# A change to a kernel

A Trainium2 kernel in raw Bass. Each change is traced through the code before it is run; then its result is given, and at the end why.

## The inputs

The reference program's inputs, by name, type and shape:

~~~text
x: float32 [16, 256, 128]
ctx_768: float32 [16, 64, 96]
mask_1x1xSxS2_bk0: bool [1, 1, 256, 64]
g_xattn: float32 [4]
g_ffn: float32 [4]
L0_xattn_Wq: float32 [128, 512]
L0_xattn_Wk: float32 [96, 512]
L0_xattn_Wv: float32 [96, 512]
L0_xattn_Wo: float32 [512, 128]
L0_xattn_bo: float32 [128]
L0_ffn_gate_w: float32 [8, 128]
L0_ffn_down_w: float32 [8, 64, 128]
L0_ffn_down_b: float32 [8, 64]
L0_ffn_up_w: float32 [8, 128, 64]
L0_ffn_up_b: float32 [8, 128]
L1_xattn_wq: float32 [128, 128]
L1_xattn_bq: float32 [128]
L1_xattn_wk: float32 [96, 128]
L1_xattn_bk: float32 [128]
L1_xattn_wv: float32 [96, 128]
L1_xattn_bv: float32 [128]
L1_xattn_wo: float32 [128, 128]
L1_xattn_bo: float32 [128]
L1_ffn_router_w: float32 [128, 8]
L1_ffn_router_b: float32 [8]
L1_ffn_we_gate: float32 [8, 128, 128]
L1_ffn_we_up: float32 [8, 128, 128]
L1_ffn_we_down: float32 [8, 128, 128]
L2_xattn_Wq: float32 [128, 1024]
L2_xattn_Wk: float32 [96, 1024]
L2_xattn_Wv: float32 [96, 1024]
L2_xattn_Wo: float32 [1024, 128]
L2_xattn_bo: float32 [128]
L2_ffn_gate_w: float32 [8, 128]
L2_ffn_gate_bias: float32 [8]
L2_ffn_w1: float32 [8, 128, 128]
L2_ffn_w3: float32 [8, 128, 128]
L2_ffn_w2: float32 [8, 128, 128]
L2_ffn_sw1: float32 [256, 128]
L2_ffn_sw3: float32 [256, 128]
L2_ffn_sw2: float32 [128, 256]
L3_xattn_ln_gamma: float32 [128]
L3_xattn_ln_beta: float32 [128]
L3_xattn_Wq: float32 [128, 1024]
L3_xattn_Wkv: float32 [96, 2048]
L3_xattn_Wo: float32 [1024, 128]
L3_xattn_bo: float32 [128]
L3_ffn_clip_x: float32 [1]
L3_ffn_clip_down: float32 [1]
L3_ffn_w_gate: float32 [352, 128]
L3_ffn_w_up: float32 [352, 128]
L3_ffn_w_down: float32 [128, 352]
~~~

## The kernel

This version passes the check below. Parts that the changes do not touch are left out, as marked.

~~~python
from collections import namedtuple
from contextlib import ExitStack
import concourse.bass as bass
from concourse import mybir
F32 = mybir.dt.float32
BF16 = mybir.dt.bfloat16
F32R = mybir.dt.float32r
U8 = mybir.dt.uint8
I32 = mybir.dt.int32
ALU = mybir.AluOpType
ACT = mybir.ActivationFunctionType
AX = mybir.AxisListType
ds = bass.ds
P = 128
BATCHES = 16
SEQ = 256
D = 128
KEYS = 64
DC = 96
TILES = BATCHES * SEQ // P
BANK = 512
# ... lines 22 to 24 left out
BN = 64
# ... lines 26 to 32 left out
        self.l, self.H, self.dh, self.K, self.scale = l, H, dh, K, dh ** -0.5
        self.C = H // 2
        self.halves = H * KEYS // BANK
        self.tile0 = TILES * l
        self.half0 = TILES * sum(b.halves for b in before)
        self.fill0 = BATCHES * sum(b.halves for b in before)
        self.small = dh < KEYS
        self.gfill0 = BATCHES * sum(b.halves for b in before if not b.small)
        self.mn0 = sum(b.H // 8 for b in before)
        self.md0 = sum(b.H // 8 for b in before if not b.small)
ATTN = []
# ... lines 44 to 53 left out
RG = 8
SLOT = 2 * P
# ... lines 56 to 62 stand in the diff
POS_OPS = 5
PICKED = {1: 8, 2: 2}
# ... lines 65 to 93 left out
class Signals:
    def __init__(self, sem):
        self.x_loaded = sem("x_loaded")
        self.small_loaded = sem("small_loaded")
# ... lines 98 to 100 left out
        self.attn_w_loaded = sem("attn_w_loaded")
# ... lines 102 to 112 left out
        self.mn_done = sem("mn_done")
# ... lines 114 to 120 stand in the diff
        self.q1_evac = sem("q1_evac")
# ... lines 122 to 125 left out
        self.add_row_made = sem("add_row_made")
# ... lines 127 to 132 left out
        self.xT_evac = sem("xT_evac")
        self.scores_done = sem("scores_done")
        self.max_done = sem("max_done")
        self.sub_done = sem("sub_done")
# ... lines 137 to 141 left out
        self.turned_evac = sem("turned_evac")
        self.out_done = sem("out_done")
        self.x_done = sem("x_done")
# ... lines 145 to 148 left out
        self.xT2_evac = sem("xT2_evac")
        self.ctx_b_done = sem("ctx_b_done")
        self.g_done = sem("g_done")
        self.g_evac = sem("g_evac")
        self.v_done = sem("v_done")
        self.v_evac = sem("v_evac")
# ... lines 155 to 170 left out
        self.router_evac = sem("router_evac")
# ... lines 172 to 175 left out
        self.rank_evac = sem("rank_evac")
# ... lines 177 to 244 left out
def is_tile(n):
    return not isinstance(n, int) or 0 <= n < TILES
def ranked(l, t):
    k, u = (t - 12) // RG, (t - 12) % RG
    return k if u == RANK_PHASE[l] and 0 <= k < 3 else None
def is_pair(n):
    return not isinstance(n, int) or 0 <= n < BATCHES // 2
def is_batch(b):
    return not isinstance(b, int) or 0 <= b < BATCHES
def done(eng, sem, n):
    if not isinstance(n, int) or n >= 0:
        eng.wait_ge(sem, n + 1)
# ... lines 257 to 262 left out
def flamingo_program(nc, io):
    with ExitStack() as ctx:
        def sb(name, shape, dt=F32):
            return ctx.enter_context(nc.sbuf_tensor(name, shape, dt))
        def ps(name, shape, dt=F32):
            return ctx.enter_context(nc.psum_tensor(name, shape, dt))
        def sem(name):
            return ctx.enter_context(nc.semaphore(name))
        S = [ps("S0", [P, 1024]), ps("S1", [P, 1024])]
        PT = ps("PT", [P, 1024])
        GV = ps("GV", [P, BANK])
        OX = ps("OX", [P, BANK])
# ... lines 275 to 281 stand in the diff
        ctxT = sb("ctxT", [P, BATCHES * KEYS])
        arena = sb("arena", [P, 12288])
        probs = arena[:, 0:4096].rearrange("p (n c) -> p n c", n=4)
        G = arena[:, 4096:8192].rearrange("p (n c) -> p n c", n=4)
        V = arena[:, 8192:10240].rearrange("p (n c) -> p n c", n=2)
# ... lines 287 to 290 left out
        wo_in = sb("wo_in", [P, 1024])
        hid3 = arena[:, :].rearrange("p (c t) -> p c t", c=3)
        M = sb("M", [P, 16, D])
        N = sb("N", [P, 16, D])
        ctx_b = sb("ctx_b", [P, 2, KEYS])
        ident = sb("ident", [P, P])
        ident_bf = sb("ident_bf", [P, P], BF16)
        ones = sb("ones", [P, P])
# ... lines 299 to 301 left out
        tg = sb("tg", [P, 8])
        bo_in = sb("bo_in", [P, 4, D])
        add_row = sb("add_row", [P, D])
        ln_g = sb("ln_g", [P, 1])
        ln_b = sb("ln_b", [P, 1])
        bq_in = sb("bq_in", [P, 1])
# ... lines 308 to 317 stand in the diff
        mask_f = sb("mask_f", [P, 2, KEYS])
# ... lines 319 to 324 left out
        xT = sb("xT", [P, 2, P])
        stats2 = sb("stats2", [P, 4, 6])
        xn2 = sb("xn2", [P, 2, D])
        nmax = sb("nmax", [P, 2, 16])
        zsum = sb("zsum", [P, 2, 16])
        zinv = sb("zinv", [P, 2, 16])
        pT = sb("pT", [P, 2, 1024])
        wd_all = sb("wd_all", [P, EXPERTS * BN])
        qT = wd_all[:, 0:2 * P].rearrange("p (a t) -> p a t", a=2)
# ... lines 334 to 431 left out
        def _(sp):
            def load(dst, src, sm):
                sp.dma_start(dst, src).then_inc(sm, 16)
# ... lines 435 to 442 stand in the diff
                    sp.dma_start(wq_in[:, 0:w], io["L1_xattn_wq"]).then_inc(s.attn_w_loaded, 16)
                    sp.dma_start(wk_in[0:DC, 0:w], io["L1_xattn_wk"]).then_inc(s.attn_w_loaded, 16)
                else:
# ... lines 446 to 456 stand in the diff
            load(gates_in[:, 4:8], io["g_ffn"].partition_broadcast(P), s.gates_loaded)
            load(clip_in[:, 0:1], io["L3_ffn_clip_x"].partition_broadcast(P), s.gates_loaded)
            load(clip_in[:, 1:2], io["L3_ffn_clip_down"].partition_broadcast(P), s.gates_loaded)
            load(bo_in[:, 0, :], io["L0_xattn_bo"].partition_broadcast(P), s.gates_loaded)
            for q in range(4):
                load(x[:, 8 * q:8 * q + 8, :], x_tok[:, 8 * q:8 * q + 8, :], s.x_loaded if q else s.x0_loaded)
            for l in range(1, 4):
                load(bo_in[:, l, :], io[f"L{l}_xattn_bo"].partition_broadcast(P), s.small_loaded)
# ... lines 465 to 471 stand in the diff
            load(mask_in[:, :, :], io["mask_1x1xSxS2_bk0"].rearrange("a b (h p) k -> p (a b h) k", p=P), s.small_loaded)
            sp.wait_ge(s.consts2, 4)
            load(wd_all[:, :], io["L0_down_T"], s.f0_loaded)
# ... lines 475 to 484 left out
            zeros = q_in[:, :, :, :].rearrange("p a c d -> p (a c d)")
# ... lines 486 to 507 left out
            def slots(l):
# ... lines 509 to 514 left out
                for j in range(SLOTS):
                    J = SLOTS * (l - 1) + j
                    sp.wait_ge(s.slot_y, J + 1)
                    sp.dma_start(sorted_rows(y_sorted, store_at, j), ys[:, J % Y_RING, :, :]).then_inc(s.y_stored[J % Y_RING], 16)
# ... lines 519 to 523 left out
            for g in range(GROUPS):
                n = 4 * group_at(3, g)
                sp.wait_ge(s.y_done, g + 1)
# ... lines 527 to 533 stand in the diff
            pool.memset(ones[:, :], 1.0).then_inc(s.consts_made, 1)
# ... lines 535 to 538 left out
            pool.memset(hmask[:, :], 1.0).then_inc(s.consts_made, 1)
# ... lines 540 to 594 left out
            def attention(a):
                def deviations(t, r):
# ... lines 597 to 608 left out
                    else:
# ... lines 610 to 613 left out
                        pool.wait_ge(s.rstd_step, NORM_STEPS * 3 + min(t + 5, TILES) + max(t, 0))
                    pool.tensor_tensor(inverse[:, r, kinds, 1], inverse[:, r, kinds, 0], neg_half[:, :].to_broadcast(wide), ALU.pow).then_inc(s.rstd_done, 1)
                def step(t, r, i, between=None):
                    T = a.tile0 + t
                    b = 2 * i + (r + 3) // 2
                    if r % 2 == 1 and is_batch(b):
# ... lines 620 to 630 stand in the diff
                            last_rows_stored(a.l - 1)
# ... lines 632 to 651 left out
                    if chunks and 0 <= t + 2 < chunks:
                        n = t + 2
                        cols = slice(256 * n, 256 * n + 256)
# ... lines 655 to 715 left out
            for b in range(0, BATCHES, 2):
                pool.load(picked, picks0[0:1, b:b + 2, :].rearrange("p b k -> p (b k)"))
                for n in range(4):
                    e = pool.snap(picked[n], min_val=0, max_val=EXPERTS - 1)
                    ins = pool.tensor_copy(wd_sel[:, b + n // 2, BN * (n % 2):BN * (n % 2) + BN], wd_all[:, ds(e * BN, BN)])
# ... lines 721 to 727 stand in the diff
            for v in range(8):
# ... lines 729 to 762 left out
        def _(act):
# ... lines 764 to 766 left out
            def gates():
                act.wait_ge(s.gates_loaded, GATES)
                act.activation(tg[:, :], gates_in[:, :], ACT.Tanh).then_inc(s.tg_made, 1)
                act.activation(sig[:, :], clip_in[:, :], ACT.Exp, scale=-1.0).then_inc(s.sig_exp, 1)
                act.wait_ge(s.tg_made, 1)
            def prep(a, between=None):
                K = a.K
                if between:
                    between()
# ... lines 776 to 782 stand in the diff
                        ins.then_inc(sm, 1)
# ... lines 784 to 797 stand in the diff
                    return
# ... lines 799 to 810 left out
            def attention(a):
                routed, rt0 = a.l in (1, 2), TILES * (a.l - 1)
                def step(t, r, i, between=None):
# ... lines 814 to 821 stand in the diff
                        pr = probs[:, (r + 1) % 4, 0:a.H * KEYS]
# ... lines 823 to 848 left out
                    def filled(k):
                        if r % 2 == 1:
# ... lines 851 to 855 left out
                            if a.l in (2, 3) and pair == 1 and kk == 0:
                                for J in range(SLOTS * (a.l - 1) - Y_RING, SLOTS * (a.l - 1)):
                                    act.wait_ge(s.y_stored[J % Y_RING], 16 * (J // Y_RING + 1))
                            dst = G[:, ds(2 * (pair % 2), 2), 256 * kk:256 * kk + 256]
                            act.activation(dst.rearrange("p b (h k) -> p h b k", h=4), GV[:, :].rearrange("p (h b k) -> p h b k", h=4, b=2),
                                           ACT.Copy).then_inc(s.g_evac, 1)
                            return
# ... lines 863 to 879 stand in the diff
                        done(act, s.q1_done, t + 3)
                        done(act, s.scores_done, a.tile0 + t + 1)
                        act.activation(qT[:, (r + 3) % 2, :], GV[:, 0:P], ACT.Identity, scale=a.scale, bias=bq_scaled[:, :]).then_inc(s.q1_evac, 1)
# ... lines 883 to 888 stand in the diff
            prep(ATTN[0], gates)
# ... lines 890 to 902 left out
            def gelu(b):
                done(act, s.up0_done, b)
                done(act, s.down0_done, b - 4)
                act.activation(h0[:, b % 4, :], S[b // 2 % 2][:, BANK * (b % 2):BANK * (b % 2) + SEQ], ACT.Gelu,
                               bias=w0col[:, 1, b:b + 1]).then_inc(s.act0_done, 1)
# ... lines 908 to 912 left out
                    gelu(b)
# ... lines 914 to 920 stand in the diff
                                         ACT.Copy if out is M else ACT.Identity, scale=scale)
                ins.then_inc(sm, 1)
            def moe(l, step):
                def one(d):
                    done(act, s.gu_done, d.k)
                    done(act, s.hid_done, d.k - 2)
                    act.activation(silu[:, d.k % 2, :], S[0][:, BANK * (d.k % 2):BANK * (d.k % 2) + BANK], ACT.Silu).then_inc(s.silu_done, 1)
# ... lines 928 to 969 left out
            def gate3(g):
                act.activation(xnT[:, ds(g * BANK, BANK)], xnT[:, ds(g * BANK, BANK)], ACT.Identity,
                               scale=sx[:, 1:2], bias=magic[:, :]).then_inc(s.x_scaled, 1)
            def integers_x(g):
# ... lines 974 to 977 left out
                act.activation(xq[:, ds(g, 1), :].rearrange("p a t -> p (a t)"), xnT[:, ds(g * BANK, BANK)], ACT.Identity,
                               bias=neg_magic[:, :]).then_inc(s.xq_made, 1)
# ... lines 980 to 1004 left out
            def integers_h(g):
# ... lines 1006 to 1008 left out
                act.activation(hq[:, g % 2, :, :], hid3[:, :, g * BANK:(g + 1) * BANK], ACT.Identity, bias=neg_magic[:, :]).then_inc(s.hq_made, 1)
# ... lines 1010 to 1015 left out
        @block.vector
# ... lines 1017 to 1033 stand in the diff
                routed = a.l in (1, 2)
                def normalised(n, slot):
                    return token_rows[a.l][:, n, 0:D] if routed and n < SPARSE else xn2[:, slot, :]
                def tokens(n):
                    return x[:, ds(tile(a.l, n), 1), :].rearrange("p a d -> p (a d)")
                def step(t, r, i, between=None):
                    def second_norm():
                        if is_tile(t - 2):
                            T, q = a.tile0 + t - 2, (r + 3) % 4
# ... lines 1043 to 1046 left out
                    def first_norm():
                        n = t + 4
                        if is_tile(n):
                            T = a.tile0 + n
                            dve.wait_ge(s.rstd_done, NORM_STEPS * a.l + t + 5)
# ... lines 1052 to 1061 stand in the diff
                            dve.tensor_tensor(xt, OX[:, 2 * P:3 * P], xt, ALU.add).then_inc(s.x_done, 1)
                    if is_tile(t + 4):
# ... lines 1064 to 1066 left out
                    if is_tile(t - 1):
                        dve.wait_ge(s.x_done, a.tile0 + t)
# ... lines 1069 to 1074 left out
                    if is_tile(t - 1):
                        dve.bn_stats(stats2[:, (r + 3) % 4, :], xt).then_inc(s.stats2_done, 1)
                    if is_tile(t + 4):
                        dve.wait_ge(s.stats_done, a.tile0 + t + 5)
                    if is_tile(t - 1):
                        dve.wait_ge(s.stats2_done, a.tile0 + t)
                    n = t + 2
# ... lines 1082 to 1089 stand in the diff
                        dve.bn_aggr(moments[:, r, 1, :], stats2[:, (r + 3) % 4, :]).then_inc(s.mv2_done, 1)
                    if is_tile(n):
                        dve.wait_ge(s.max_done, T + 1)
                        done(dve, s.turned, a.half0 + a.halves * (n - 4) + a.halves - 1)
                        dve.tensor_tensor(probs[:, j, 0:W].rearrange("p (h k) -> p h k", h=H), sc,
                                          nmax[:, p, 0:H].unsqueeze(2).to_broadcast([P, H, KEYS]), ALU.add).then_inc(s.sub_done, 1)
# ... lines 1096 to 1098 left out
                    if is_tile(n):
                        T, p, j = a.tile0 + n, (r + 1) % 2, (r + 1) % 4
# ... lines 1101 to 1413 left out
            def up_weights(b):
                if b % 2 == 0:
                    dve.load(picked, picks0[0:1, b:b + 2, :].rearrange("p b k -> p (b k)"))
                for k in range(2):
                    rows = slice(BN * k, BN * k + BN)
# ... lines 1419 to 1421 left out
            def add0(b):
                done(dve, s.down0_done, b)
                xb = x[:, 2 * b:2 * b + 2, :].rearrange("p t d -> p (t d)")
# ... lines 1425 to 1431 stand in the diff
                    if b + 3 < BATCHES:
# ... lines 1433 to 1677 left out
        def _(pe):
            def mm(out, lhsT, rhs, start=True, stop=True):
                return pe.matmul(out, lhsT, rhs, start=start, stop=stop)
# ... lines 1681 to 1692 left out
            def prep(a):
                K = a.K
                pe.wait_ge(s.attn_w_loaded, W_LOADS[a.l])
                if a.l == 0:
                    pe.wait_ge(s.ctxT_evac, 2)
                for q in range(a.H // 8):
                    heads = [(h, slice(P * (h // 2 % 4), P * (h // 2 % 4) + P), slice(64 * (h % 2), 64 * (h % 2) + 64))
                             for h in range(8 * q, 8 * q + 8)]
                    for h, cols, rows in heads:
                        c = h // 2
                        ins = mm(m_banks[q][h % 2][0:K, cols], wk_in[rows, c * K:c * K + K], wq_in[rows, c * P:c * P + P])
                    ins.then_inc(s.m_done, 1)
                    for h, cols, rows in heads:
                        c = h // 2
                        ins = mm(n_banks[q][h % 2][0:K, cols], wv_in[rows, c * K:c * K + K], wo_in[rows, c * P:c * P + P])
                    ins.then_inc(s.mn_done, 1)
                if a.l == 0:
                    keep_busy(WARM_MN, S[0])
                pe.wait_ge(s.m_evac, a.mn0 + a.H // 8)
                pe.wait_ge(s.n_evac, a.mn0 + a.H // 8)
            def fold(a, n):
                q, K = n // 2, a.K
# ... lines 1715 to 1722 left out
                for h in range(8 * q, 8 * q + 8):
                    c, rows = h // 2, slice(64 * (h % 2), 64 * (h % 2) + 64)
# ... lines 1725 to 1728 left out
            def rank(l, k):
# ... lines 1730 to 1737 left out
                mm(out, ones[0:1, :], base_row[:, :, :], start=False).then_inc(s.rank_done, 1)
            def keys1():
                K = DC + 1
# ... lines 1741 to 1755 stand in the diff
                def step(t, r, i, between=None):
                    n = t + 2
                    if is_tile(n):
                        T, p = a.tile0 + n, r % 2
                        gb = 2 * i + (r + 2) // 2
                        pe.wait_ge(s.xT_evac, T + 1)
                        done(pe, s.sub_done, T - 2)
                        if a.small:
                            pe.wait_ge(s.q1_evac, n + 1)
                            pe.wait_ge(s.kbd_made, gb + 1)
                        else:
                            pair = i + (r + 2) // 4
                            pe.wait_ge(s.g_evac, a.gfill0 + 2 * a.halves * pair + 2 * a.halves)
                            gs = ds(2 * (pair % 2) + ((r + 2) // 2) % 2, 1)
                        for k in range(a.halves):
                            o = S[p][:, BANK * k:BANK * k + BANK]
                            cols = slice(BANK * k, BANK * k + BANK)
                            if a.small:
                                rows = slice(64 * k, 64 * k + 64)
                                ins = mm(o, qT[rows, p, :], G[rows, ((r + 2) // 2) % 2, 0:BANK])
                            else:
                                ins = mm(o, xT[:, p, :], G[:, gs, cols].rearrange("p a c -> p (a c)"), stop=a.l != 3)
                            if a.l == 3:
# ... lines 1779 to 1785 stand in the diff
                                done(pe, s.xT_evac, a.tile0 + min(t + 2, TILES - 1))
                                done(pe, s.xT2_evac, a.tile0 + max(min(t - 4, TILES - 1), -1))
                                if routed:
                                    done(pe, s.router_evac, rt0 + max(t - 5, -1))
                                if routed and ranked(a.l, t - 1) is not None:
                                    pe.wait_ge(s.rank_evac, 3 * (a.l - 1) + ranked(a.l, t - 1) + 1)
                        else:
                            pe.wait_ge(s.x_done, a.tile0 + t)
# ... lines 1794 to 1806 left out
                    if is_tile(t + 3):
                        pe.wait_ge(s.xn_done, a.tile0 + t + 4)
                        pe.transpose(OX[:, 0:P], xn[:, (r + 3) % 2, :], ident[:, :]).then_inc(s.xT_done, 1)
                    if is_tile(t - 3):
# ... lines 1811 to 1816 stand in the diff
                            if a.small or not is_pair(pair):
                                return
                            if k == 0:
                                done(pe, s.v_evac, a.fill0 + a.halves * (2 * i + (r + 3) // 2) - 1)
                                if isinstance(t, int) and t == FIRST + 2:
                                    done(pe, s.g_evac, a.gfill0 + kk - 1)
                                if a.l == 0:
                                    pe.wait_ge(s.ctxT_evac, 2)
                            else:
                                done(pe, s.g_evac, a.gfill0 + 2 * a.halves * pair + kk - 1)
                            for h in range(4):
                                ins = mm(GV[:, P * h:P * h + P], M[0:K, 4 * kk + h, :], ctxT[0:K, ds(group_at(a.l, pair) * P, P)])
                            ins.then_inc(s.g_done, 1)
                        else:
                            b = 2 * i + (r + 2) // 2
                            if not is_batch(b):
                                return
                            par = ((r + 2) // 2) % 2
# ... lines 1835 to 1853 stand in the diff
                        done(pe, s.turned_evac, a.half0 + a.halves * (t - 1) + k)
# ... lines 1855 to 1858 left out
                    def output():
                        vb = 2 * i + r // 2
                        pe.wait_ge(s.v_evac, a.fill0 + a.halves * vb + a.halves)
                        if is_tile(t + 3):
                            pe.wait_ge(s.xT_evac, a.tile0 + t + 4)
                        if is_tile(t - 3):
                            pe.wait_ge(s.xT2_evac, a.tile0 + t - 2)
                        if routed and is_tile(t - 4):
                            pe.wait_ge(s.router_evac, rt0 + t - 3)
                        if routed and ranked(a.l, t) is not None:
                            pe.wait_ge(s.rank_evac, 3 * (a.l - 1) + ranked(a.l, t) + 1)
                        for c in range(a.C):
                            if c % 4 == 0:
                                done(pe, s.turned_evac, a.half0 + a.halves * t + c // 4)
                            ins = mm(OX[:, 2 * P:3 * P], pT[:, r % 2, P * c:P * c + P], V[:, (r // 2) % 2, P * c:P * c + P],
                                     start=(c == 0), stop=(c == a.C - 1))
                        ins.then_inc(s.out_done, 1)
                    if isinstance(t, int) and t in DRAIN:
# ... lines 1877 to 1884 stand in the diff
                        turn(0)
                    if is_tile(t) and a.halves == 2:
# ... lines 1887 to 1905 stand in the diff
            step = attention(ATTN[0])
# ... lines 1907 to 1909 left out
            pe.wait_ge(s.xT2_evac, TILES)
            pe.wait_ge(s.f0_loaded, F0)
            pe.wait_ge(s.small_loaded, SMALL)
            pe.wait_ge(s.n_evac, ATTN[2].mn0)
# ... lines 1914 to 1926 left out
            for k in range(2):
                rows = slice(BN * k, BN * k + BN)
# ... lines 1929 to 1964 left out
            def moe(l, step):
                E = ffn_tiles[l]
# ... lines 1967 to 2071 left out
                for n, d in enumerate(last):
# ... lines 2073 to 2076 left out
                        beside(step, OPENING_EXPERT[l][d.e], next_gate_up)
# ... lines 2078 to 2094 stand in the diff
            for n in range(3):
                if n == 2:
# ... lines 2097 to 2100 left out
            mm(GV[:, 0:D], ones[:, :], row_d[:, :]).then_inc(s.q3_rs, 1)
# ... lines 2102 to 2124 left out
            down3(1, 1)
            with pe.Fori(1, 4) as i:
# ... lines 2127 to 2133 stand in the diff
ROUTE = {"pooled": 1, "exp0_ready": 3, "second0_ready": 8, "picked0": 10, "gates0": 20}
Q3 = {"inverses": 6, "weights": 10, "x_scale": 3, "h_scale": 3 + GROUPS + 2}
_INS = ["x", "ctx_768", "mask_1x1xSxS2_bk0", "g_xattn", "g_ffn",
# ... lines 2137 to 2143 stand in the diff
        "L3_xattn_ln_gamma", "L3_xattn_ln_beta", "L3_xattn_Wo", "L3_xattn_bo",
        "L3_ffn_clip_x", "L3_ffn_clip_down", "L3_ffn_w_gate", "L3_ffn_w_up", "L3_ffn_w_down"]
def kernel(**inputs):
# ... lines 2147 to 2149 left out
    nc = bacc.Bacc("TRN2", target_bir_lowering=False, num_devices=1)
# ... lines 2151 to 2162 stand in the diff
        wq = np.asarray(inputs[f"L{l}_xattn_Wq"])
        if l == 3:
            wk, wv = np.split(np.asarray(inputs["L3_xattn_Wkv"]), 2, axis=1)
# ... lines 2166 to 2173 left out
        laid_out[name] = inputs[name]
    for name in laid_out:
        a = np.ascontiguousarray(laid_out[name])
        arrays[f"in_{name}"] = a
        io[name] = nc.dram_tensor(f"in_{name}", a.shape, mybir.dt.from_np(a.dtype), kind="ExternalInput").ap()
    io["out"] = nc.dram_tensor("out", (BATCHES, SEQ, D), F32, kind="ExternalOutput").ap()
# ... lines 2180 to 2182 left out
~~~

## The check

Each version is built for the chip and then run in the instruction-level simulator with its race detector on. The run must end, and the outputs must be finite and agree with the reference within bounds. A version can fail by a data race, a semaphore race, a deadlock, NaN or inf, wrong values, a read of memory that it has not written, or a refusal by the build. The simulator fills memory that was never written with NaN and refuses most reads of bytes that still belong to an earlier tile. The race detector takes semaphore waits and drains, with what follows from them, as order. Queue order serves between TensorE's matmuls and transposes, except in the row-tile case below; on another engine it does not order a compute instruction's write after an earlier compute instruction's read, whatever the distance. It also counts as data races, when nothing orders them, two engines on one PSUM bank and 32-partition quadrant, reads included; two matmuls from different row tiles of one tiling mode into one bank and quadrant; and two Pool instructions in which different Q7 cores both read or both write the same 16 partitions, the cores being counted from each operand's start partition. A wait on an engine's compute instruction covers its earlier compute instructions. Most reads of SBUF or PSUM bytes last written under another tensor's name are refused, padding included.

## Change 1, to the kernel above

~~~diff
--- before.py
+++ after.py
@@ -56,7 +56,7 @@
 CAP = SPARSE * P + SLOT
 SLOTS = 2 * SPARSE * P // SLOT + EXPERTS - 1
 ROW = D + 1
-X_RING, Y_RING = 6, 4
+X_RING, Y_RING = 10, 4
 SCATTER_FROM = {1: 20, 2: 21}
 PICK_OPS, PICK0 = {1: 19, 2: 26}, {1: 20, 2: 96}
 LAST_PICK0 = {1: PICK0[1] + 3 * 19, 2: PICK0[2] + 3 * 26}
@@ -114,7 +114,8 @@
         self.m_done = sem("m_done")
         self.m_evac = sem("m_evac")
         self.n_evac = sem("n_evac")
-        self.kvm_made = sem("kvm_made")
+        self.attn_done = sem("attn_done")
+        self.attn_evac = sem("attn_evac")
         self.kT_done = sem("kT_done")
         self.wq1_copied = sem("wq1_copied")
         self.q1_done = sem("q1_done")
@@ -275,7 +276,6 @@
         halves = lambda t: (t[:, 0:BANK], t[:, BANK:2 * BANK])
         m_banks = [halves(PT), halves(S[0])]
         n_banks = [(GV[:, :], OX[:, :]), halves(S[1])]
-        n1_banks = [halves(S[1]), (GV[:, :], S[0][:, 0:BANK])]
         x = sb("x", [P, TILES, D])
         xnT_wide = sb("xnT", [P, SPARSE + TILES * P])
         xnT = xnT_wide[:, SPARSE:]
@@ -308,10 +308,11 @@
         hmask = sb("hmask", [P, 16])
         half_heads = sb("half_heads", [P, 8])
         bq_scaled = sb("bq_scaled", [P, 1])
-        wvT1 = sb("wvT1", [P, DC + 1])
         table = sb("table", [P, 1])
-        kvm_a = arena[:, 10368:10368 + 8 * (DC + 1)].rearrange("p (h k) -> p h k", h=8)
-        kvm_b = arena[:, 11392:11392 + 8 * (DC + 1)].rearrange("p (h k) -> p h k", h=8)
+        v_blocks_in = arena[0:DC + 1, 10368:10880]
+        v_blocks = N[0:DC + 1, 0:4, :].rearrange("p h d -> p (h d)").rearrange("p (e c) -> p e c", e=2)
+        wo1 = N[:, 4, :]
+        attnT = N[:, 5:7, :]
         kT = M[:, 0:8, :].rearrange("p h d -> p (h d)")
         wq1 = M[:, 8, :]
         mask_in = sb("mask_in", [P, 2, KEYS], U8)
@@ -435,8 +436,10 @@
             def attention_weights(a):
                 l = a.l
                 if l:
-                    sp.wait_ge(s.mn_done, a.mn0)
+                    sp.wait_ge(s.mn_done, a.md0)
                 if l == 2:
+                    sp.wait_ge(s.kT_done, 2)
+                    sp.wait_ge(s.n_evac, a.mn0)
                     sp.wait_ge(s.wq1_copied, 1)
                 w = a.H * a.dh
                 if l == 1:
@@ -446,11 +449,12 @@
                     sp.dma_start(wq_in[:, 0:w], io[f"L{l}_q_T"]).then_inc(s.attn_w_loaded, 16)
                     sp.dma_start(wk_in[:, 0:w * DC // P], io[f"L{l}_k_T"]).then_inc(s.attn_w_loaded, 16)
                     sp.dma_start(wv_in[:, 0:w * DC // P], io[f"L{l}_v_T"]).then_inc(s.attn_w_loaded, 16)
-                wo = io[f"L{l}_xattn_Wo"] if l != 1 else io["L1_xattn_wo"]
+                wo = io[f"L{l}_xattn_Wo"] if l != 1 else io["L1_o_rows"]
                 sp.dma_start(wo_in[:, 0:w].rearrange("p (c n) -> p c n", n=D),
                              wo.rearrange("(c p) n -> p c n", p=P)).then_inc(s.attn_w_loaded, 16)
                 if l == 1:
                     sp.dma_start(wk_in[DC:DC + 1, 0:P], io["L1_xattn_bk"].rearrange("(a n) -> a n", a=1)).then_inc(s.attn_w_loaded, 16)
+                    sp.dma_start(v_blocks_in, io["L1_v_blocks"]).then_inc(s.attn_w_loaded, 16)
             sp.dma_start(ctx_in[:, :, :], io["ctx_768"].rearrange("b k d -> (b k) d").rearrange("(n p) d -> p n d", p=P)).then_inc(s.ctx_loaded, 16)
             attention_weights(ATTN[0])
             load(gates_in[:, 0:4], io["g_xattn"].partition_broadcast(P), s.gates_loaded)
@@ -465,7 +469,6 @@
             load(ln_g[:, :], io["L3_xattn_ln_gamma"].rearrange("(p a) -> p a", a=1), s.small_loaded)
             load(ln_b[:, :], io["L3_xattn_ln_beta"].rearrange("(p a) -> p a", a=1), s.small_loaded)
             load(bq_in[:, :], io["L1_xattn_bq"].rearrange("(p a) -> p a", a=1), s.small_loaded)
-            load(wvT1[:, :], io["L1_v_T"], s.small_loaded)
             load(router_b[:, :], io["L1_ffn_router_b"].partition_broadcast(P), s.small_loaded)
             load(gbias[:, :], io["L2_ffn_gate_bias"].partition_broadcast(P), s.small_loaded)
             load(gwT[:, :, :].rearrange("p a e -> p (a e)"), io["gates_T"], s.small_loaded)
@@ -527,7 +530,7 @@
                 sp.dma_start(out_tok[:, n:n + 4, :], x[:, n:n + 4, :]).then_inc(stored[g % 2], 16)
             for n in range(2):
                 sp.wait_ge(stored[n], 16 * (GROUPS // 2))
-        W_LOADS = [64, 128, 192, 256]
+        W_LOADS = [64, 144, 208, 272]
         @block.gpsimd
         def _(pool):
             pool.memset(ident[:, :], 0.0).then_inc(s.consts_made, 1)
@@ -620,11 +623,6 @@
                         par = ((r + 3) // 2) % 2
                         done(pool, s.v_done, a.fill0 + a.halves * (b - 2) + a.halves - 1)
                         pool.tensor_copy(ctx_b[0:DC + 1, par, :], ctxT[0:DC + 1, ds(batch_at(a.l, b) * KEYS, KEYS)]).then_inc(s.ctx_b_done, 1)
-                    if a.l == 0 and isinstance(t, int) and t in (25, 27):
-                        pool.wait_ge(s.small_loaded, SMALL)
-                        half, heads = (kvm_a, slice(0, 8)) if t == 25 else (kvm_b, slice(8, 16))
-                        pool.tensor_tensor(half[:, :, :], wvT1[:, :].unsqueeze(1).to_broadcast([P, 8, DC + 1]),
-                                           hmask[:, heads].unsqueeze(2).to_broadcast([P, 8, DC + 1]), ALU.mult).then_inc(s.kvm_made, 1)
                     deviations(t, r)
                     if a.l in (2, 3):
                         if t == -2:
@@ -721,7 +719,6 @@
                     if n % 2:
                         ins.then_inc(s.wd_made, 1)
             pool.wait_ge(s.m_evac, ATTN[2].mn0)
-            pool.wait_ge(s.mn_done, ATTN[2].mn0)
             step = attention(ATTN[1])
             opening(step)
             straight(step)
@@ -776,7 +773,7 @@
                 for q in range(a.H // 8):
                     for out, banks, sm, func, scale in ((M, m_banks[q], s.m_evac, ACT.Copy, a.scale),
                                                         (N, n_banks[q], s.n_evac, ACT.Identity, tg[0:K, a.l:a.l + 1])):
-                        act.wait_ge(s.m_done if out is M else s.mn_done, (a.md0 if out is M else a.mn0) + q + 1)
+                        act.wait_ge(s.m_done if out is M else s.mn_done, a.md0 + q + 1)
                         by_parity = out[0:K, 8 * q:8 * q + 8, :].rearrange("p (c e) d -> p e c d", e=2)
                         for e in range(2):
                             ins = act.activation(by_parity[:, e, :, :], banks[e][0:K, :].rearrange("p (c d) -> p c d", d=D), func, scale=scale)
@@ -784,14 +781,11 @@
             def keys1(q):
                 act.wait_ge(s.kT_done, q + 1)
                 act.activation(kT[:, BANK * q:BANK * q + BANK], S[0][:, BANK * q:BANK * q + BANK], ACT.Copy).then_inc(s.m_evac, 1)
-            def values1(q):
-                a1 = ATTN[1]
-                act.wait_ge(s.mn_done, a1.mn0 + q + 1)
-                by_parity = N[0:a1.K, 8 * q:8 * q + 8, :].rearrange("p (c e) d -> p e c d", e=2)
-                for e in range(2):
-                    ins = act.activation(by_parity[:, e, :, :], n1_banks[q][e][0:a1.K, :].rearrange("p (c d) -> p c d", d=D),
-                                         ACT.Identity, scale=tg[0:a1.K, 1:2])
-                ins.then_inc(s.n_evac, 1)
+            def values1():
+                act.wait_ge(s.attn_w_loaded, W_LOADS[1])
+                act.activation(N[0:DC + 1, 0:4, :].rearrange("p h d -> p (h d)"), v_blocks_in, ACT.Copy).then_inc(s.n_evac, 1)
+            def output1():
+                act.activation(wo1, wo_in[:, 0:D], ACT.Copy).then_inc(s.n_evac, 1)
             def route_exponential(l, t):
                 k, u = (t - 12) // 8, (t - 12) % 8
                 if t < 12 or k > 2:
@@ -814,8 +808,10 @@
                     if a.l == 0 and isinstance(t, int):
                         if t in (32, 33):
                             keys1(t - 32)
-                        if t in (34, 35):
-                            values1(t - 34)
+                        if t == 34:
+                            values1()
+                        if t == 35:
+                            output1()
                     n = t + 1
                     if is_tile(n):
                         done(act, s.sub_done, a.tile0 + n)
@@ -863,17 +859,21 @@
                         b = 2 * i + (r + 2) // 2
                         if not is_batch(b):
                             return
-                        done(act, s.v_done, a.fill0 + a.halves * b + k)
+                        done(act, s.v_done, a.fill0 + a.halves * b + (1 if a.small else k))
+                        if a.small:
+                            act.activation(V[:, ((r + 2) // 2) % 2, 0:2 * P], GV[:, 2 * P:4 * P], ACT.Copy).then_inc(s.v_evac, 2)
+                            return
                         if k == 0:
                             done(act, s.out_done, a.tile0 + 2 * b - 3)
                         act.activation(V[:, ((r + 2) // 2) % 2, BANK * k:BANK * k + BANK], GV[:, :], ACT.Copy).then_inc(s.v_evac, 1)
-                    if a.halves == 2:
+                    if a.halves == 2 and not a.small:
                         filled(0)
                     n = t
                     if is_tile(n):
                         for k in range(a.halves):
                             done(act, s.turned, a.half0 + a.halves * n + k)
-                            done(act, s.out_done, a.tile0 + n - 2)
+                            if not a.small:
+                                done(act, s.out_done, a.tile0 + n - 2)
                             act.activation(pT[:, r % 2, BANK * k:BANK * k + BANK], PT[:, BANK * k:BANK * k + BANK],
                                            ACT.Copy).then_inc(s.turned_evac, 1)
                     if a.small and is_tile(t + 3):
@@ -883,6 +883,10 @@
                     if between:
                         between()
                     filled(a.halves - 1)
+                    if a.small and is_tile(t):
+                        done(act, s.attn_done, t)
+                        done(act, s.out_done, a.tile0 + t - 2)
+                        act.activation(attnT[:, r % 2, :], GV[:, P:2 * P], ACT.Copy).then_inc(s.attn_evac, 1)
                     if routed:
                         route_exponential(a.l, t)
                 return step
@@ -914,7 +918,7 @@
             def fold_evac(a, n):
                 out, sm, made, scale = ((M, s.m_evac, s.m_done, a.scale), (N, s.n_evac, s.mn_done, tg[0:DC, a.l:a.l + 1]))[n % 2]
                 q = n // 2
-                act.wait_ge(made, (a.md0 if out is M else a.mn0) + q + 1)
+                act.wait_ge(made, a.md0 + q + 1)
                 by_parity = out[0:DC, 8 * q:8 * q + 8, :].rearrange("p (c e) d -> p e c d", e=2)
                 for e in range(2):
                     ins = act.activation(by_parity[:, e, :, :], (GV, OX)[e][0:DC, :].rearrange("p (c d) -> p c d", d=D),
@@ -1017,17 +1021,14 @@
         def _(dve):
             dve.memset(ctxT[DC:P, :], 1.0).then_inc(s.ctx_ones, 1)
             def prep(a):
-                if a.l:
-                    dve.wait_ge(s.add_row_made, 2 * a.l)
-                dve.tensor_scalar(add_row[:, :], bo_in[:, a.l, :], tg[:, a.l:a.l + 1], 1.0 if a.small else 1.0 / a.H, ALU.mult, ALU.mult).then_inc(s.add_row_made, 1)
-                dve.wait_ge(s.add_row_made, 2 * a.l + 1)
+                n = 2 * max(a.l - 1, 0)
+                if n:
+                    dve.wait_ge(s.add_row_made, n)
+                dve.tensor_scalar(add_row[:, :], bo_in[:, a.l, :], tg[:, a.l:a.l + 1], 1.0 / a.H, ALU.mult, ALU.mult).then_inc(s.add_row_made, 1)
+                dve.wait_ge(s.add_row_made, n + 1)
                 row = N[DC:DC + 1, 0:a.H, :]
                 bias = add_row[DC:DC + 1, :].unsqueeze(1).to_broadcast([1, a.H, D])
-                if a.small:
-                    dve.wait_ge(s.n_evac, a.mn0 + a.H // 8)
-                    dve.tensor_tensor(row[:, 0, :], row[:, 0, :], add_row[DC:DC + 1, :], ALU.add).then_inc(s.add_row_made, 1)
-                else:
-                    dve.tensor_copy(row, bias).then_inc(s.add_row_made, 1)
+                dve.tensor_copy(row, bias).then_inc(s.add_row_made, 1)
             def attention(a):
                 H = a.H
                 W = H * KEYS
@@ -1052,10 +1053,22 @@
                             done(dve, s.xT_done, T - 2)
                             dve.tensor_scalar(xn[:, r % 2, :], tokens(n), moments[:, r, 0, 0:1],
                                               inverse[:, r, 0, 1:2], ALU.subtract, ALU.mult).then_inc(s.xn_done, 1)
+                    def score_max():
+                        n = t + 2
+                        if is_tile(n):
+                            p = r % 2
+                            dve.wait_ge(s.scores_done, a.tile0 + n + 1)
+                            dve.tensor_reduce(nmax[:, p, 0:H], S[p][:, 0:W].rearrange("p (h k) -> p h k", h=H), AX.X, ALU.max,
+                                              negate=True).then_inc(s.max_done, 1)
+                    if a.small:
+                        score_max()
                     if is_tile(t - 1):
                         T, xt = a.tile0 + t - 1, tokens(t - 1)
                         dve.wait_ge(s.out_done, T + 1)
-                        if a.l == 3:
+                        if a.small:
+                            dve.scalar_tensor_tensor(out=xt, in0=OX[:, 2 * P:3 * P], scalar=tg[:, 1:2], in1=xt,
+                                                     op0=ALU.mult, op1=ALU.add).then_inc(s.x_done, 1)
+                        elif a.l == 3:
                             dve.scalar_tensor_tensor(out=xt, in0=OX[:, 2 * P:3 * P], scalar=mask_row[:, (r + 1) % 2:(r + 1) % 2 + 1], in1=xt,
                                                      op0=ALU.add, op1=ALU.add).then_inc(s.x_done, 1)
                         else:
@@ -1082,8 +1095,8 @@
                     if is_tile(n):
                         T, p, j = a.tile0 + n, r % 2, (r + 2) % 4
                         sc = S[p][:, 0:W].rearrange("p (h k) -> p h k", h=H)
-                        dve.wait_ge(s.scores_done, T + 1)
-                        dve.tensor_reduce(nmax[:, p, 0:H], sc, AX.X, ALU.max, negate=True).then_inc(s.max_done, 1)
+                        if not a.small:
+                            score_max()
                     if is_tile(t + 4):
                         dve.bn_aggr(moments[:, r, 0, :], stats[:, r, :]).then_inc(s.mv_done, 1)
                     if is_tile(t - 1):
@@ -1425,7 +1438,6 @@
                 dve.tensor_tensor(xb, PT[:, BANK * (b % 2):BANK * (b % 2) + SEQ], xb, ALU.add).then_inc(s.x0_done, 1)
             for b in range(3):
                 up_weights(b)
-            prep(ATTN[1])
             step1 = attention(ATTN[1])
             for b in range(BATCHES):
                 def batch():
@@ -1741,15 +1753,6 @@
                 pe.wait_ge(s.attn_w_loaded, W_LOADS[1])
                 for q in range(2):
                     mm(S[0][:, BANK * q:BANK * q + BANK], wk_in[0:K, 0:P], ctxT[0:K, BANK * q:BANK * q + BANK]).then_inc(s.kT_done, 1)
-            def values1(q):
-                K = DC + 1
-                pe.wait_ge(s.kvm_made, q + 1)
-                if q == 1:
-                    pe.wait_ge(s.m_evac, ATTN[1].mn0 + 1)
-                for h in range(8):
-                    cols = slice(P * (h // 2), P * (h // 2) + P)
-                    ins = mm(n1_banks[q][h % 2][0:K, cols], (kvm_a, kvm_b)[q][:, h, :], wo_in[:, 0:P])
-                ins.then_inc(s.mn_done, 1)
             def attention(a):
                 H, K = a.H, a.K
                 routed, rt0 = a.l in (1, 2), TILES * (a.l - 1)
@@ -1779,7 +1782,14 @@
                                 ins = mm(o.rearrange("p (h k) -> p h k", h=8), ident_bf[:, :],
                                          mask_add[:, p, :].unsqueeze(1).to_broadcast([P, 8, KEYS]), start=False)
                         ins.then_inc(s.scores_done, 1)
-                    if is_tile(t + 3) or is_tile(t - 3) or (routed and is_tile(t - 4)):
+                    if a.small:
+                        done(pe, s.x_done, a.tile0 + min(t - 2, TILES - 1))
+                        done(pe, s.xT_evac, a.tile0 + min(t + 2, TILES - 1))
+                        done(pe, s.xT2_evac, a.tile0 + max(min(t - 4, TILES - 1), -1))
+                        done(pe, s.router_evac, max(t - 5, -1))
+                        if ranked(a.l, t - 1) is not None:
+                            pe.wait_ge(s.rank_evac, ranked(a.l, t - 1) + 1)
+                    elif is_tile(t + 3) or is_tile(t - 3) or (routed and is_tile(t - 4)):
                         if isinstance(t, int):
                             done(pe, s.x_done, a.tile0 + min(t - 1, TILES - 1))
                             if not is_tile(t - 1):
@@ -1811,6 +1821,29 @@
                         pe.wait_ge(s.xn2_done, a.tile0 + t - 2)
                         src = token_rows[a.l][:, t - 3, 0:D] if routed and t - 3 < SPARSE else xn2[:, (r + 1) % 2, :]
                         pe.transpose(OX[:, P:2 * P], src, ident[:, :]).then_inc(s.xT2_done, 1)
+                    def output1():
+                        out = OX[:, 2 * P:3 * P]
+                        mm(out, ones[0:1, :], bo_in[0:1, 1, :], stop=False)
+                        pe.wait_ge(s.attn_evac, t)
+                        mm(out, attnT[:, (r + 1) % 2, :], wo1, start=False).then_inc(s.out_done, 1)
+                    def values1():
+                        b = 2 * i + (r + 2) // 2
+                        if r % 2 == 1 or not is_batch(b):
+                            return
+                        pe.wait_ge(s.ctx_b_done, BATCHES + b + 1)
+                        done(pe, s.v_evac, a.fill0 + 2 * b - 1)
+                        for e in range(2):
+                            ins = mm(GV[64 * e:64 * e + 64, 2 * P:4 * P], ctx_b[0:DC + 1, ((r + 2) // 2) % 2, :], v_blocks[:, e, :])
+                        ins.then_inc(s.v_done, 2)
+                    def heads1():
+                        pe.wait_ge(s.v_evac, a.fill0 + 2 * (2 * i + r // 2) + 2)
+                        for c in range(8):
+                            if c % 4 == 0:
+                                done(pe, s.turned_evac, a.half0 + 2 * t + c // 4)
+                            rows = slice(32 * (c % 4), 32 * (c % 4) + 32)
+                            ins = mm(GV[rows, P:2 * P], V[:, (r // 2) % 2, 32 * c:32 * c + 32], pT[:, r % 2, P * c:P * c + P],
+                                     start=c < 4, stop=c >= 4)
+                        ins.then_inc(s.attn_done, 1)
                     def fill(k):
                         if r % 2 == 1:
                             pair, kk = i + (r + 5) // 4, k + (a.halves if r == 1 else 0)
@@ -1835,19 +1868,16 @@
                             if k == 0:
                                 pe.wait_ge(s.ctx_b_done, BATCHES * a.l + b + 1)
                                 m = b + 1 if not isinstance(b, int) else min(b + 1, BATCHES - 1)
-                                if a.small:
-                                    pe.wait_ge(s.q1_evac, t + 3)
-                                else:
-                                    done(pe, s.g_evac, a.gfill0 + a.halves * m + a.halves - 1)
+                                done(pe, s.g_evac, a.gfill0 + a.halves * m + a.halves - 1)
                             else:
                                 done(pe, s.v_evac, a.fill0 + a.halves * b + k - 1)
-                                if a.small:
-                                    pe.wait_ge(s.q1_evac, t + 4)
                             rhs = N[0:DC + 1, 8 * k:8 * k + 8, :].rearrange("p (c e) d -> p e c d", e=2)
                             for e in range(2):
                                 ins = mm(GV[64 * e:64 * e + 64, :].rearrange("p (c d) -> p c d", d=D), ctx_b[0:DC + 1, par, :], rhs[:, e, :, :])
                             ins.then_inc(s.v_done, 1)
-                    if a.halves == 2:
+                    if a.small and is_tile(t - 1):
+                        output1()
+                    if a.halves == 2 and not a.small:
                         fill(0)
                     def turn(k):
                         pe.wait_ge(s.probs_done, a.tile0 + t + 1)
@@ -1877,8 +1907,6 @@
                         pe.wait_ge(s.sub_done, a.tile0 + TILES - 1)
                         if a.l == 0 and t == 31:
                             keys1()
-                        elif a.l == 0 and t in (33, 34):
-                            values1(t - 33)
                         else:
                             keep_busy(WARM_DRAIN, S[0][:, 0:P] if a.l else S[1][:, 0:P])
                     if is_tile(t):
@@ -1887,19 +1915,18 @@
                         turn(1)
                     if a.small and is_tile(t + 3):
                         pe.wait_ge(s.xT_evac, a.tile0 + t + 4)
-                        if r % 2 == 0:
-                            done(pe, s.v_evac, a.fill0 + a.halves * (2 * i + (r + 2) // 2))
-                        else:
-                            done(pe, s.v_evac, a.fill0 + a.halves * (2 * i + (r + 1) // 2) + a.halves - 1)
+                        done(pe, s.q1_evac, t + 2)
                         mm(GV[:, 0:P], wq1, xT[:, (r + 3) % 2, :]).then_inc(s.q1_done, 1)
                     if between:
                         between()
-                    if not a.small:
+                    if a.small:
+                        values1()
+                        if is_tile(t):
+                            heads1()
+                    else:
                         fill(a.halves - 1)
-                    if is_tile(t):
-                        output()
-                    if a.small:
-                        fill(1)
+                        if is_tile(t):
+                            output()
                 return step
             prep(ATTN[0])
             pe.wait_ge(s.add_row_made, 2)
@@ -2078,17 +2105,16 @@
                     else:
                         next_gate_up()
                     down(d)
-            pe.wait_ge(s.add_row_made, 4)
             straight(step1)
             step2 = attention(ATTN[2])
             moe(1, step2)
             pe.wait_ge(s.hid_done, k0[2])
-            pe.wait_ge(s.add_row_made, 6)
+            pe.wait_ge(s.add_row_made, 4)
             straight(step2)
             step3 = attention(ATTN[3])
             moe(2, step3)
             pe.wait_ge(s.hid_done, k_end)
-            pe.wait_ge(s.add_row_made, 8)
+            pe.wait_ge(s.add_row_made, 6)
             straight(step3)
             pe.wait_ge(s.q_step, Q3["weights"])
             pe.wait_ge(s.q_round, 27)
@@ -2127,7 +2153,7 @@
                 for r in range(2):
                     down3(2 * i + r, r)
 GATES = 5 * 16
-SMALL = 11 * 16
+SMALL = 10 * 16
 F0 = 5 * 16
 WARM_UP, WARM_WEIGHTS, WARM_MN, WARM_DRAIN = 8, 2, 6, 2
 WARM_POOLED, WARM_PICKS, WARM_COLUMNS = 4, 14, 6
@@ -2137,7 +2163,7 @@
         "L0_xattn_Wo", "L0_xattn_bo",
         "L0_ffn_down_b", "L0_ffn_up_b",
         "L1_xattn_wq", "L1_xattn_bq", "L1_xattn_wk", "L1_xattn_bk",
-        "L1_xattn_wo", "L1_xattn_bo",
+        "L1_xattn_bo",
         "L1_ffn_router_w", "L1_ffn_router_b", "L1_ffn_we_gate", "L1_ffn_we_up", "L1_ffn_we_down",
         "L2_xattn_Wo", "L2_xattn_bo",
         "L2_ffn_gate_bias",
@@ -2151,12 +2177,19 @@
     arrays, io = {}, {}
     laid_out = {
         "gates_T": np.concatenate([np.asarray(inputs["L0_ffn_gate_w"]).T, np.asarray(inputs["L2_ffn_gate_w"]).T], axis=1),
-        "L1_v_T": np.concatenate([np.asarray(inputs["L1_xattn_wv"]), np.asarray(inputs["L1_xattn_bv"])[None, :]], axis=0).T,
+        "L1_o_rows": np.asarray(inputs["L1_xattn_wo"]).reshape(2, 4, 16, D).transpose(1, 0, 2, 3).reshape(P, D),
+        "L1_v_blocks": np.zeros((DC + 1, 2, 8, 32), np.float32),
         "L0_down_T": np.asarray(inputs["L0_ffn_down_w"]).transpose(2, 0, 1).reshape(D, EXPERTS * BN),
         "L0_up_T": np.asarray(inputs["L0_ffn_up_w"]).transpose(2, 0, 1).reshape(BN, EXPERTS * D),
     }
     def by_head_pair(w):
         return w.T.reshape(-1, P, w.shape[0]).transpose(1, 0, 2).reshape(P, -1)
+    wv1 = np.concatenate([np.asarray(inputs["L1_xattn_wv"]), np.asarray(inputs["L1_xattn_bv"])[None, :]], axis=0).reshape(DC + 1, 8, 2, 8)
+    for e in range(2):
+        for c in range(8):
+            at = 16 * (c // 4) + 8 * e
+            laid_out["L1_v_blocks"][:, e, c, at:at + 8] = wv1[:, c, e, :]
+    laid_out["L1_v_blocks"] = laid_out["L1_v_blocks"].reshape(DC + 1, 512)
     def by_expert(w, shared):
         return np.concatenate([w.transpose(2, 0, 1), shared.reshape(2, P, D).transpose(2, 0, 1)], axis=1).reshape(D, -1)
     for l in (0, 2, 3):
~~~

### Trace

**1. Hunks in order.**
- `X_RING` goes from 6 to 10.
- `kvm_made` is removed; `attn_done` and `attn_evac` are added. `n1_banks` is removed.
- `wvT1` and `kvm_a/b` are removed. `v_blocks_in` (arena columns 10368:10880) and `v_blocks`, `wo1`, `attnT` (slices of N) are added.
- SP: layer 2's weight loads wait on `kT_done` 2 and `n_evac`. A ninth layer 1 load makes `W_LOADS` 64, 144, 208, 272, and `SMALL` is 10.
- Pool: the kvm products and one `mn_done` wait are removed.
- ACT: `values1`/`output1` copy into N, both `mn_done` bases become `md0`, V is evacuated once per batch, and an `attnT` evacuation is added.
- DVE: `prep(ATTN[1])` is removed, `add_row_made` is recounted, `score_max` moves earlier for layer 1, and x is updated by `scalar_tensor_tensor`.
- PE: the projection into N is removed, the OX waits are rewritten, and `output1`, `values1` and `heads1` are added. The GV waits change.
- Host: `L1_o_rows` and `L1_v_blocks` are laid out.

**2. Load counts.** Layer 0 keeps 4 loads (64). Layer 1 has wq, wk, wv, wo, bk as before plus the blocks. The old increment was 64, or four loads; one more gives 80, so 144. The following entries each add 64. `SMALL` loses wvT1, 11 to 10. Counts agree.

**3. Host layout against the matmuls.** Head h = 2c+e. The block column for c is 32c + 16(c//4) + 8e. `heads1` puts c on GV rows 32(c%4), so head 2c+e lands on row 32(c%4) + 16(c//4) + 8e. `L1_o_rows` reshapes to (2, 4, 16) and transposes to (4, 2, 16), giving row 32(c%4) + 16(c//4) + (8e+j). For c=5, e=1 both give 32+16+8 = 56. The zero columns make c and c+4 add into disjoint rows. Values are right.

**4. Accumulation flags in `heads1`.** `start=c < 4` clears one quadrant each for c = 0..3, and c = 4..7 add there. By the Trainium skill's PSUM page, `first_mm` clears bits over the bank in that quadrant and leaves data. The q1 and value columns are finished groups, so nothing is lost.

**5. Do the copies into N meet `n_evac`?** `values1` and `output1` each give 1, and the layer has H//8 = 2. `ATTN[2].mn0` is still reached, and PE waits for it before layer 1. `mn_done` gets no layer 1 increments, so `md0` is its correct base. `add_row_made` runs 2, then 4, then 6, and `n = 2 * max(a.l - 1, 0)` gives 2 for layer 2 and 4 for layer 3. These close.

**6. GV bank, PE side.** GV is `[P, BANK]`, one 2 KiB bank. Its columns now hold q1 (0:P), attn (P:2P) and values (2P:4P). PE writes them and ACT reads them. At step t, PE first issues
`mm(GV[:, 0:P], wq1, xT[:, (r + 3) % 2, :]).then_inc(s.q1_done, 1)`
for tile t+3, then `values1()`, then `heads1()`. ACT, on `q1_done`, runs `act.activation(qT[:, (r + 3) % 2, :], GV[:, 0:P], ...).then_inc(s.q1_evac, 1)`. Does anything hold the two later PE writers until that read ends?

**7. By hand, t = -2** (i = -1, r = 2). `done(pe, s.q1_evac, t + 2)` asks for `q1_evac >= 1`, which is tile 0. PE issues q1 of tile 1. `values1` has b = 0. It waits for `ctx_b_done >= 17`, a Pool copy of context, and for `v_evac` of the previous batch, at an earlier value. Neither follows ACT's read of tile 1's q1, which makes `q1_evac` 2. PE then writes `GV[0:64, 2P:4P]` and `GV[64:128, 2P:4P]`. ACT reads `GV[:, 0:P]` in all four quadrants, enabled by `q1_done` alone. The columns are disjoint but the bank and quadrants are the same. The PSUM page says such a pair collides whatever the columns.

**8. By hand, t = 8** (i = 2, r = 0). q1 of tile 11 is issued after `q1_evac >= 11` (tile 10). `values1` takes b = 5, and its `v_evac` wait is for batch 4, evacuated at ACT step 6. `heads1` waits for `v_evac` of batch 4 and for `turned_evac` of tile 8, both halves. ACT's step 8 does the pT copies before the q1 evacuation, so `turned_evac` does not cover it. `q1_evac` 12 is first asked for by the scores of step 9. Tile 11's q1 read is therefore unordered with both writers. The removed `fill` held `pe.wait_ge(s.q1_evac, t + 4)` for exactly this pair, and no replacement is printed.

**9. Last q1, t = 28** (r = 0). q1 of tile 31 is followed by `values1` for b = 15 and `heads1` for tile 28, with the same gap. In `straight` no `between` of PE work stands in it that waits on `q1_evac` as far as the printed lines show.

**10. The reverse direction.** Before q1 of t+3, `output1` waited `attn_evac >= t`, which covers ACT's step t-1 reads of attn and V. That direction closes.

**11. OX bank.** At step t, PE transposes tile t+3 into `OX[:, 0:P]` and tile t-3 into `OX[:, P:2P]`. Then `output1` writes `OX[:, 2P:3P]`, beginning with the `ones`/`bo_in` matmul before any wait. The old `output` first waited `xT_evac` t+4 and `xT2_evac` t-2. The waits printed above the transposes cover only `xT_evac` t+3 and `xT2_evac` t-3, the previous step. At t = 8, the reader of tile 11's xT may be in the bank while PE writes the output of tile 7. The evacuating lines are left out, but they must read OX after `xT_done`, from another engine. This is a second conflict of the same kind. The next step's x_done wait, `min(t - 2, TILES - 1)`, does cover DVE's read of the older output.

**12. DVE order.** `score_max` of t+2 comes before the `out_done` wait of t-1. PE issues the scores of t+2 before `output1` of t-1, and those scores need only `sub_done` of tile t. No cycle appears. `scalar_tensor_tensor` has one PSUM input, OX, with x and the pointer scalar tg in SBUF, which is legal.

**13. Space.** Four more `X_RING` entries grow a buffer whose declaration is left out, so a total cannot be formed.

**14. Weighing.** The missing order between ACT's q1 evacuation and PE's `values1`/`heads1` writes to GV holds from step -2 of layer 1 on every schedule. The OX conflict follows in kind. Values and counts otherwise agree, and no deadlock is seen. The forecast is a data race reported on a PSUM bank.

Verdict before the run: it fails with a data race (chance of passing: 4 in 100).

### Result

The version failed with a data race.

~~~text
PsumBankConflict: PSUM bank conflict (core 0): Activation READ(GV) and the earlier PE WRITE(GV) both use PSUM bank 6, partitions 0-31, and nothing orders them: the earlier instruction is PE instruction #603 and engine Activation is only synchronized with PE instructions through #602.
Prior Instruction I-13288 :  PE Matmult wait:S[v_evac]>=16 out=[dt.float32@GV_set+256:[[512, 64], [1, 256]]] in=[dt.float32@N_set:[[2048, 97], [1, 256]], dt.float32@ctx_b_set:[[128, 97], [1, 64]]] start_tensor_calc=True stop_tensor_calc=True tile_size=(128, 64) tile_position=(0, 0) 
Current Instruction I-4779 : ACT Activation wait:S[scores_done]>=32 out=[dt.float32@wd_all_set+128:[[512, 128], [1, 128]]] in=[dt.float32@GV_set:[[512, 128], [1, 128]], dt.float32@bq_scaled_set:[[1, 128], [1, 1]], 0.3535533905932738, 0] func=ActivationFunctionType.Identity  update:S[q1_evac]++1
~~~

## Trying a fix

Steps 7 and 11. Message: instruction #603 (`S[v_evac]>=16`, batch 0) against ACT's `scores_done>=32` read of q1 at t = -2. The same slip: the V read against `heads1`. For OX, output before the transposes avoids waiting on `router_evac`, likely later than `out_done` on DVE.

~~~diff
--- before.py
+++ after.py
@@ -1790,4 +1790,10 @@
                         if ranked(a.l, t - 1) is not None:
                             pe.wait_ge(s.rank_evac, ranked(a.l, t - 1) + 1)
+                        if is_tile(t - 1):
+                            mixed = OX[:, 2 * P:3 * P]
+                            mm(mixed, ones[0:1, :], bo_in[0:1, 1, :], stop=False)
+                            pe.wait_ge(s.attn_evac, t)
+                            mm(mixed, attnT[:, (r + 1) % 2, :], wo1, start=False).then_inc(s.out_done, 1)
+                            pe.wait_ge(s.x_done, a.tile0 + t)
                     elif is_tile(t + 3) or is_tile(t - 3) or (routed and is_tile(t - 4)):
                         if isinstance(t, int):
@@ -1822,9 +1828,4 @@
                         src = token_rows[a.l][:, t - 3, 0:D] if routed and t - 3 < SPARSE else xn2[:, (r + 1) % 2, :]
                         pe.transpose(OX[:, P:2 * P], src, ident[:, :]).then_inc(s.xT2_done, 1)
-                    def output1():
-                        out = OX[:, 2 * P:3 * P]
-                        mm(out, ones[0:1, :], bo_in[0:1, 1, :], stop=False)
-                        pe.wait_ge(s.attn_evac, t)
-                        mm(out, attnT[:, (r + 1) % 2, :], wo1, start=False).then_inc(s.out_done, 1)
                     def values1():
                         b = 2 * i + (r + 2) // 2
@@ -1836,4 +1837,5 @@
                             ins = mm(GV[64 * e:64 * e + 64, 2 * P:4 * P], ctx_b[0:DC + 1, ((r + 2) // 2) % 2, :], v_blocks[:, e, :])
                         ins.then_inc(s.v_done, 2)
+                        pe.wait_ge(s.v_evac, a.fill0 + 2 * b + 2)
                     def heads1():
                         pe.wait_ge(s.v_evac, a.fill0 + 2 * (2 * i + r // 2) + 2)
@@ -1876,6 +1878,4 @@
                                 ins = mm(GV[64 * e:64 * e + 64, :].rearrange("p (c d) -> p c d", d=D), ctx_b[0:DC + 1, par, :], rhs[:, e, :, :])
                             ins.then_inc(s.v_done, 1)
-                    if a.small and is_tile(t - 1):
-                        output1()
                     if a.halves == 2 and not a.small:
                         fill(0)
@@ -1921,4 +1921,6 @@
                         between()
                     if a.small:
+                        if is_tile(t + 3):
+                            pe.wait_ge(s.q1_evac, t + 4)
                         values1()
                         if is_tile(t):
~~~

Each GV read by ACT now ends before the next PE write there. On OX the previous step's readers are awaited, then the output is written, then `x_done` of that tile holds the transposes back. DVE needs only the scores already issued, so no cycle shows. All counts stay. The risk is a left-out line that writes OX elsewhere or orders an evacuation differently, or a second hidden fault in the arena, N or the larger ring. Chance of passing: 66 in 100.

The patched version passed the check.

The reported conflict is gone and the whole check passes; the patched version was not run on a chip. The patch cures the fault: the GV waits put ACT's reads before later PE writes. It gives up the overlap of those reads, and of DVE's read of the output, with later PE work. The try's "DVE needs only the scores already issued" leaves out `out_done`: DVE waits for it before it raises `x_done`, and PE issues the matmul that raises it just before its own wait, so those printed waits form no cycle. The OX hunks rest partly on left-out evacuations, the order of `router_evac` on DVE being a guess, and no run tested them alone.

## Why change 1 failed

The rule is in the check text and in the Trainium skill's PSUM page: two engines that access one bank and quadrant at the same time collide, even at disjoint columns, and the check reports such a pair when nothing orders it. In the earlier kernel the waits `pe.wait_ge(s.q1_evac, t + 3)` and `t + 4` in `fill` kept ACT's q1 read ahead of the value writes; the change removed them.

A chip can go wrong here too: for a PE write that overlaps an ACT read, the PSUM page reports error 1004 and mostly wrong data in the read. Whether the two overlap in time here was not run.

The trace in hindsight. Step 7 decided it and names the reported pair. False steps:
- Step 1, "A ninth layer 1 load": it is layer 1's fifth (80/16), ninth overall.
- Step 2, "wq, wk, wv, wo, bk as before": 64/16 is four; the `L1` branch prints wq and wk, then wo and bk follow, no wv.
- Step 7, "enabled by `q1_done` alone": ACT's read also waits for `scores_done`, here 32, which layer 0's scores already give, so the finding stands.
- Step 10, "`output1` waited": not at t = -1 or 0, where `is_tile(t - 1)` is false. The step also misses the V read against `heads1`: at an even step `heads1` waits for the batch of its own tile, not for the next batch, which `values1` has just written and ACT is still to read.
- Step 12, "need only `sub_done`": they also wait for `xT_evac`, `q1_evac` and `kbd_made`.

Step 11's OX conflict rests partly on left-out evacuations and is likely; the first run stopped earlier, and the patched version writes the output before that step's transposes. The results do not settle steps 8, 9 or 11. On step 13, the version was built and ran, so the larger ring did not make the build refuse it.

To carry over. When separate results are packed into the columns of one PSUM bank and waits are dropped, check for each access that every other engine's read or write of that bank and quadrant is ordered before or after it, the first pipeline steps included.
